# A change to a kernel

A Trainium2 kernel in Tile for eight cores. Each change is traced through the code before it is run; then its result is given, and at the end why.

## The inputs

From the reference program:

~~~python
kernel_name = 'mk_audio_tower_d1_tok_audfeat1024_r4_675259'
~~~

The reference program's inputs, by name, type and shape, before any split over the cores:

~~~text
x: bfloat16 [8, 750, 256]
L0_tok_W: bfloat16 [256, 768]
L0_tok_b: bfloat16 [256]
L0_attn_Wk: bfloat16 [256, 256]
L0_attn_Wq: bfloat16 [256, 256]
L0_attn_Wv: bfloat16 [256, 256]
L0_attn_Wp: bfloat16 [256, 256]
L0_attn_bp: bfloat16 [256]
L0_ffn_w1: bfloat16 [4, 256, 1024]
L0_ffn_b1: bfloat16 [4, 1024]
L0_ffn_w2: bfloat16 [4, 1024, 256]
L0_ffn_b2: bfloat16 [4, 256]
L0_ffn_wr: bfloat16 [256, 4]
L0_ffn_br: bfloat16 [4]
~~~

## The kernel

This version passes the check below.

~~~python
import numpy as np
import ml_dtypes
import concourse.bass as bass
import concourse.tile as tile
from concourse import mybir
from concourse.libnrt import PhysicalAddress, get_dma_mask_from_physical, logical_to_physical_core_id
BF = mybir.dt.bfloat16
F32 = mybir.dt.float32
ACT = mybir.ActivationFunctionType
ALU = mybir.AluOpType
AX = mybir.AxisListType
ENG = mybir.EngineType
T = 744
TS = [128, 128, 128, 128, 128, 104]
Q0 = [0, 384]
QN = [384, 360]
EXP_SET = "natural_log_exp_and_others"
GELU_SET = "gelu_and_others"
def input_shard_spec():
    return {"x": (("core_a", "core_b", "hbm"), None, None)}
def _consts():
    ident = np.eye(128, dtype=np.float32)
    mix = np.zeros((3, 128, 128), np.float32)
    onesp = np.zeros((3, 128, 128), np.float32)
    for k in range(3):
        for a in range(4):
            for b in range(4):
                if a != b:
                    mix[k, 32 * a, 32 * b + k] = 1.0
        for b in range(4):
            onesp[k, 0:4, 32 * b + k] = 1.0
    row0 = np.zeros((128, 128), np.float32)
    row0[0, :] = 1.0
    return np.concatenate([ident, row0, *mix, *onesp], axis=1).astype(ml_dtypes.bfloat16)
def _cf():
    p = np.arange(128)
    even = ((p % 32) < 16).astype(np.float32)
    tri = np.zeros((4, 4), np.float32)
    for e in range(4):
        for j in range(e):
            tri[e, j] = 1.0
    eps = np.full((128, 1), 1e-5, np.float32)
    hm = (p[:, None] // 16 == np.arange(8)[None, :]).astype(np.float32)
    return np.concatenate(
        [even[:, None], 1 - even[:, None], np.tile(tri.reshape(1, 16), (128, 1)), eps, hm], axis=1
    ).astype(np.float32)
def kernel(tc, ins, outs):
    nc = tc.nc
    out = outs[0]
    x = ins["x"]
    V, S, G, PE = nc.vector, nc.scalar, nc.gpsimd, nc.tensor
    cdram = nc.inline_tensor(_consts(), name="kconst_bf")
    cfdram = nc.inline_tensor(_cf(), name="kconst_f")
    with (
        tc.sbuf_pool(name="per", bufs=1) as per,
        tc.sbuf_pool(name="work", bufs=2) as work,
        tc.sbuf_pool(name="slow", bufs=1) as slow,
        tc.psum_pool(name="psS", bufs=2) as psS,
        tc.psum_pool(name="psO", bufs=1) as psO,
        tc.psum_pool(name="psM", bufs=1) as psM,
        tc.psum_pool(name="psF", bufs=2) as psF,
    ):
        cb = per.tile([128, 8, 128], BF, name="cb")
        cf = per.tile([128, 27], F32, name="cf")
        xs = per.tile([128, 6, 256], BF, name="xs")
        tw = per.tile([128, 2, 768], BF, name="tw")
        aw = per.tile([128, 4, 2, 256], BF, name="aw")
        w1 = [per.tile([128, 2, 1024], BF, name=f"w1_{e}") for e in range(4)]
        w2 = [per.tile([128, 8, 256], BF, name=f"w2_{e}") for e in range(4)]
        b1r = per.tile([32, 128], BF, name="b1r")
        b2r = per.tile([4, 256], BF, name="b2r")
        wr = per.tile([128, 2, 4], BF, name="wr")
        bb = per.tile([128, 2, 256], BF, name="bb")
        bbc = per.tile([128, 256], BF, name="bbc")
        bpb = per.tile([128, 256], BF, name="bpb")
        brb = per.tile([128, 4], BF, name="brb")
        xT = [per.tile([128, 2, 512], BF, name="xTa"), per.tile([128, 2, 384], BF, name="xTb")]
        twT = per.tile([128, 6, 256], BF, name="twT")
        awT = [per.tile([128, 2, 256], BF, name=f"awT{i}") for i in range(4)]
        h = [per.tile([128, 256], F32, name=f"h{i}") for i in range(6)]
        h2 = [per.tile([128, 256], F32, name=f"hr{i}") for i in range(6)]
        lgs = [per.tile([128, 3, 4], F32, name=f"lgs{i}") for i in range(2)]
        sels = [per.tile([128, 3, 4], F32, name=f"sels{i}") for i in range(2)]
        anchor = [per.tile([128, 1], F32, name=f"anc{i}") for i in range(2)]
        hn = [per.tile([128, 3, 256], BF, name=f"hn{i}") for i in range(2)]
        hnT = [per.tile([128, 2, 384], BF, name=f"hnT{i}") for i in range(2)]
        qT = [per.tile([128, 2, 384], BF, name=f"qT{i}") for i in range(2)]
        kM = [per.tile([128, 2, 8, 384], BF, name=f"kM{i}") for i in range(2)]
        v1 = [per.tile([128, 3, 16, 17], BF, name=f"v1_{i}") for i in range(2)]
        b1c = per.tile([128, 32], F32, name="b1c")
        gpad = per.tile([128, 32], BF, name="gpad")
        cg = per.tile([128, 256], BF, name="cg")
        dmat = per.tile([128, 3, 256], BF, name="dmat")
        y = [per.tile([128, 3, 256], BF, name=f"y{i}") for i in range(2)]
        yT = [per.tile([128, 2, 384], BF, name=f"yT{i}") for i in range(2)]
        xnT = [per.tile([128, 2, 384], BF, name=f"xnT{i}") for i in range(2)]
        gt = [per.tile([128, 3, 4], F32, name=f"gt{i}") for i in range(2)]
        gp = [per.tile([128, 4, 32], BF, name=f"gp{i}") for i in range(2)]
        ot = [per.tile([128, 3, 256], BF, name=f"ot{i}") for i in range(2)]
        hT = [[per.tile([128, 8, 384], BF, name=f"hT{e}")] for e in range(4)]
        rcs = [per.tile([128, 2, 3, 8, 1], F32, name=f"rc{i}") for i in range(2)]
        flag = [per.tile([1, 1], mybir.dt.int32, name=f"flag{i}") for i in range(2)]
        Pt = [per.tile([128, 2, 384], BF, name=f"P{i}") for i in range(8)]
        pcount = [0]
        every = per.tile([128, 7, 6, 256], BF, name="every")
        warm = per.tile([128, 512], BF, name="warm")
        V.memset(warm[:], 0.0)
        nc.sync.dma_start(xs[:, 0:2, :], x[0, 0:256, :].rearrange("(t p) d -> p t d", p=128))
        nc.scalar.dma_start(cb[:, 0:2, :], cdram[:, 0:256].rearrange("p (k c) -> p k c", c=128))
        nc.sync.dma_start(xs[:, 2:4, :], x[0, 256:512, :].rearrange("(t p) d -> p t d", p=128))
        nc.scalar.dma_start(tw[:], ins["L0_tok_W"][:, :].rearrange("(c p) d -> p c d", p=128))
        nc.scalar.dma_start(b1r[:], ins["L0_ffn_b1"][:, :].rearrange("e (m p) -> (e m) p", p=128))
        for i, n in ((0, "Wq"), (1, "Wk"), (2, "Wv"), (3, "Wp")):
            nc.sync.dma_start(aw[:, i, :, :], ins["L0_attn_" + n][:, :].rearrange("(c p) d -> p c d", p=128))
        V.memset(bb[:], 0.0)
        G.dma_start(cf[:], cfdram[:, :])
        nc.sync.dma_start(bb[0:1, 0, :], ins["L0_tok_b"][:].unsqueeze(0))
        nc.sync.dma_start(xs[:, 4, :], x[0, 512:640, :])
        nc.sync.dma_start(xs[0:110, 5, :], x[0, 640:750, :])
        nc.sync.dma_start(bb[0:1, 1, :], ins["L0_attn_bp"][:].unsqueeze(0))
        nc.sync.dma_start(bbc[:], ins["L0_tok_b"][:].unsqueeze(0).broadcast_to([128, 256]))
        nc.sync.dma_start(wr[:], ins["L0_ffn_wr"][:, :].rearrange("(c p) e -> p c e", p=128))
        nc.sync.dma_start(brb[:], ins["L0_ffn_br"][:].unsqueeze(0).broadcast_to([128, 4]))
        for e in range(4):
            nc.sync.dma_start(w1[e][:], ins["L0_ffn_w1"][e, :, :].rearrange("(c p) h -> p c h", p=128))
        nc.sync.dma_start(bpb[:], ins["L0_attn_bp"][:].unsqueeze(0).broadcast_to([128, 256]))
        nc.sync.dma_start(b2r[:], ins["L0_ffn_b2"][:, :])
        nc.sync.dma_start(cb[:, 2:8, :], cdram[:, 256:1024].rearrange("p (k c) -> p k c", c=128))
        for e in range(4):
            nc.sync.dma_start(w2[e][:], ins["L0_ffn_w2"][e, :, :].rearrange("(m p) d -> p m d", p=128))
        ident = cb[:, 0, :]
        row0 = cb[:, 1, :]
        onesc = per.tile([128, 1], BF, name="onesc")
        V.memset(onesc[:], 1.0)
        V.memset(v1[0][:, :, :, 16:17], 1.0)
        V.memset(v1[1][:, :, :, 16:17], 1.0)
        for P in Pt:
            G.memset(P[:, :, 232:384], 0.0)
        G.memset(gp[0][:], 0.0)
        G.memset(gp[1][:], 0.0)
        G.memset(ot[1][:, 2, :], 0.0)
        V.memset(rcs[0][:], 1.0)
        V.memset(rcs[1][:], 1.0)
        nhalf = per.tile([128, 3], F32, name="nhalf")
        V.memset(nhalf[:], -0.5)
        man = tc.manual_schedule(engines={ENG.Activation})
        man.__enter__()
        S.preload_act_table_set(GELU_SET)
        def big(dt=F32, n=512):
            return psS.tile([128, 2, n], dt, name="S", tag="S")
        def misc(shape, dt=F32):
            return psM.tile(shape, dt, name="m", tag="m")
        def fbank(shape, dt=F32):
            return psF.tile(shape, dt, name="f", tag="f")
        def obank(shape, dt=F32):
            return psO.tile(shape, dt, name="po", tag="po")
        def xpose_x(g):
            tl = range(0, 4) if g == 0 else range(4, 6)
            if g == 0:
                for c in range(2):
                    p = fbank([128, 512], BF)
                    for k, i in enumerate(tl):
                        PE.transpose(p[:, k * 128:k * 128 + 128], xs[:, i, c * 128:(c + 1) * 128], ident)
                    (V.tensor_copy if c == 0 else S.copy)(xT[0][:, c, :], p[:])
                V.tensor_copy(xT[1][:, :, 0:128], xT[0][:, :, 384:512])
                return
            p = misc([128, 2, 256], BF)
            for c in range(2):
                for k, i in enumerate(tl):
                    n = 128 if i < 5 else 110
                    PE.transpose(p[:, c, k * 128:k * 128 + n], xs[0:n, i, c * 128:(c + 1) * 128], ident[0:n, 0:n])
            V.tensor_copy(xT[1][:, :, 128:366], p[:, :, 0:238])
        def xpose_tw():
            for o in range(2):
                p = misc([128, 768], BF) if o == 0 else obank([128, 768], BF)
                for k in range(6):
                    PE.transpose(p[:, k * 128:(k + 1) * 128], tw[:, o, k * 128:(k + 1) * 128], ident)
                pv = p[:].rearrange("p (k o) -> p k o", k=6)
                if o == 0:
                    V.tensor_copy(twT[:, :, 0:128], pv)
                else:
                    S.copy(twT[:, 0:3, 128:256], pv[:, 0:3, :])
                    S.copy(twT[:, 3:6, 128:256], pv[:, 3:6, :])
        def xpose_aw(w, dve):
            p = big(BF, 1024)
            for m in range(2):
                for o in range(2):
                    for c in range(2):
                        PE.transpose(p[:, m, (c * 2 + o) * 128:(c * 2 + o + 1) * 128], aw[:, w + m, o, c * 128:(c + 1) * 128], ident)
            for m in range(2):
                (V.tensor_copy if dve else S.copy)(awT[w + m][:].rearrange("p c q -> p (c q)"), p[:, m, 0:512])
        lnw = {}
        def conv_tile(hf, k):
            if k == 0:
                lnw[hf] = (work.tile([128, 3, 6], F32, name="st"), work.tile([128, 3, 2], F32, name="mv"))
                if hf == 1:
                    V.memset(lnw[hf][1][:], 1.0)
            st, mv = lnw[hf]
            n = TS[3 * hf + k]
            hk = h[3 * hf + k]
            if (hf, k) in ((0, 2), (1, 0)):
                p = big()[:, 0, 0:256]
            else:
                p = fbank([128, 256])
            pk = p[0:n, :]
            if hf == 0:
                PE.matmul(pk, row0[:, 0:n], bb[:, 0, :], start=True, stop=False)
            for j in range(3):
                for c in range(2):
                    t0 = k * 128 + 3 * j
                    PE.matmul(pk, xT[hf][:, c, t0:t0 + n], twT[:, j * 2 + c, :], start=(hf == 1 and j == 0 and c == 0), stop=(j == 2 and c == 1))
            if hf == 0:
                V.bn_stats(st[0:n, k, :], pk)
                V.bn_aggr(mv[0:n, k, :], st[0:n, k, :])
                if k == 2:
                    ln1_rs(0)
                S.copy(hk[0:n, :], pk)
            else:
                V.tensor_tensor(hk[0:n, :], pk, bbc[0:n, :], op=ALU.add)
                V.bn_stats(st[0:n, k, :], hk[0:n, :])
                V.bn_aggr(mv[0:n, k, :], st[0:n, k, :])
        def ln1_rs(hf):
            mv = lnw[hf][1]
            rs = work.tile([128, 3], F32, name="rs")
            S.activation(rs[:], mv[:, :, 1], ACT.Ln, bias=cf[:, 18:19])
            S.activation(rs[:], rs[:], ACT.Exp, scale=-0.5)
            lnw[hf] = lnw[hf] + (rs,)
        def ln1(hf):
            if hf == 1:
                ln1_rs(hf)
            st, mv, rs = lnw[hf]
            for k in range(3):
                n = TS[3 * hf + k]
                V.tensor_scalar(hn[hf][0:n, k, :], h[3 * hf + k][0:n, :], mv[0:n, k, 0:1], rs[0:n, k:k + 1], op0=ALU.subtract, op1=ALU.mult)
        def xpose(dst, src, hf, psum):
            for c in range(2):
                for k in range(3):
                    n = TS[3 * hf + k]
                    PE.transpose(psum[:, c, k * 128:k * 128 + n], src[0:n, k, c * 128:(c + 1) * 128], ident[0:n, 0:n])
            V.tensor_copy(dst[:, :, 0:QN[hf]], psum[:, :, 0:QN[hf]])
        def qk(hf, hg):
            n = QN[hf]
            for w in (1, 0):
                p = fbank([128, 384])
                for c in range(2):
                    PE.matmul(p[:, 0:n], awT[w][:, c, hg * 128:(hg + 1) * 128], hnT[hf][:, c, 0:n], start=(c == 0), stop=(c == 1))
                if w == 0:
                    if hf == 0 and hg == 0:
                        S.copy(qT[hf][:, hg, 0:n], p[:, 0:n])
                    else:
                        V.tensor_copy(qT[hf][:, hg, 0:n], p[:, 0:n])
                else:
                    kk = work.tile([128, 384], BF, name="kk")
                    V.tensor_copy(kk[:, 0:n], p[:, 0:n])
                    for hl in range(8):
                        V.tensor_scalar(kM[hf][:, hg, hl, 0:n], kk[:, 0:n], cf[:, 19 + hl:20 + hl], None, op0=ALU.mult)
        def vproj(hf):
            for k in range(3):
                n = TS[3 * hf + k]
                p = fbank([128, 256])
                for c in range(2):
                    PE.matmul(p[0:n, :], hnT[hf][:, c, k * 128:k * 128 + n], awT[2][:, c, :], start=(c == 0), stop=(c == 1))
                V.tensor_copy(v1[hf][0:n, k, :, 0:16], p[0:n, :].rearrange("p (h d) -> p h d", h=16))
        UNITS = [
            [[(0, 0, 384)], [(1, 128, 256), (2, 256, 128)]],
            [[(0, 0, 360)], [(1, 0, 360)], [(2, 0, 360)], [(3, 0, 360)], [(4, 128, 232), (5, 256, 104)]],
        ]
        po_t = {}
        po_new = set()
        def unit_qk(hf, hg, pr, u):
            st = big()
            for a in range(2):
                off = 0
                for (kt, qo, n) in UNITS[hf][u]:
                    kn = TS[kt]
                    PE.matmul(
                        st[0:kn, a, off:off + n],
                        kM[kt // 3][:, hg, 2 * pr + a, (kt % 3) * 128:(kt % 3) * 128 + kn],
                        qT[hf][:, hg, qo:qo + n],
                        start=True, stop=True, skip_group_check=True,
                    )
                    off += n
            return st
        def unit_exp(hf, u, st, P):
            off = 0
            for (kt, qo, n) in UNITS[hf][u]:
                kn = TS[kt]
                S.activation(P[0:kn, :, off:off + n], st[0:kn, :, off:off + n], ACT.Exp, scale=0.25)
                if kt >= 3 * hf:
                    G.affine_select(
                        P[0:kn, :, off:off + kn], P[0:kn, :, off:off + kn],
                        pattern=[[0, 2], [1, kn]], compare_op=ALU.is_ge, fill=0.0, base=0, channel_multiplier=-1,
                    )
                off += n
        def av(hf, hg, pr, u, P):
            if (hf, hg) not in po_t:
                po_t[hf, hg] = psO.tile([128, 3, 136], F32, name="po", tag="po")
                po_new.add((hf, hg))
            po = po_t[hf, hg]
            for a in range(2):
                hl = 2 * pr + a
                off = 0
                for (kt, qo, nn) in UNITS[hf][u]:
                    kn = TS[kt]
                    for qt in range(qo // 128, 3):
                        g = hf * 3 + qt
                        c0 = off + qt * 128 - qo
                        PE.matmul(
                            po[:, qt, hl * 17:hl * 17 + 17],
                            P[0:kn, a, c0:c0 + 128],
                            v1[kt // 3][0:kn, kt % 3, hg * 8 + hl, :],
                            start=(hf, hg) in po_new, stop=(kt == g), skip_group_check=True,
                        )
                        po_new.discard((hf, hg))
                    off += nn
        def norm(hf, hg):
            po = po_t[hf, hg]
            pv = po[:].rearrange("p t (h d) -> p t h d", d=17)
            rc = rcs[hf][:, hg]
            for (a, b, n) in ([(0, 3, 128)] if hf == 0 else [(0, 2, 128), (2, 3, 104)]):
                V.reciprocal(rc[0:n, a:b], pv[0:n, a:b, :, 16:17])
                V.tensor_tensor(
                    y[hf][0:n, a:b, hg * 128:(hg + 1) * 128].rearrange("p t (h d) -> p t h d", d=16),
                    pv[0:n, a:b, :, 0:16], rc[0:n, a:b].broadcast_to([n, b - a, 8, 16]), op=ALU.mult)
        def check(hf):
            r = rcs[hf][:].rearrange("p a b c d -> p (a b c d)")
            mm = work.tile([128, 2], F32, name="mm")
            ok = work.tile([128, 2], F32, name="ok")
            bad = work.tile([128, 1], BF, name="bad")
            V.tensor_reduce(mm[:, 0:1], r, axis=AX.X, op=ALU.max)
            V.tensor_reduce(mm[:, 1:2], r, axis=AX.X, op=ALU.min)
            V.tensor_scalar(ok[:, 0:1], mm[:, 0:1], 1e20, None, op0=ALU.is_le)
            V.tensor_scalar(ok[:, 1:2], mm[:, 1:2], 1e-30, ok[:, 0:1], op0=ALU.is_ge, op1=ALU.mult)
            V.tensor_scalar(bad[:], ok[:, 1:2], -1.0, 1.0, op0=ALU.mult, op1=ALU.add)
            pf = misc([1, 1])
            PE.matmul(pf[:], bad[:], onesc[:], start=True, stop=True)
            V.tensor_copy(flag[hf][:], pf[:])
        def safe_attention(hf):
            wk = [min(384, T - 384 * b) for b in range(hf + 1)]
            with tc.For_i(0, 8, 1) as hl:
                for hg in range(2):
                    for qt in range(3):
                        g = 3 * hf + qt
                        n = TS[g]
                        st = big()
                        for b in range(hf + 1):
                            w = min(wk[b], 128 * (g + 1) - 384 * b)
                            PE.matmul(st[0:n, b, 0:w], qT[hf][:, hg, qt * 128:qt * 128 + n],
                                      kM[b][:, hg, bass.ds(hl, 1), 0:w].rearrange("p h t -> p (h t)"), start=True, stop=True)
                        nk = min(T, 128 * (g + 1))
                        sc = slow.tile([128, 768], F32, name="sc")
                        for b in range(hf + 1):
                            w = min(wk[b], nk - 384 * b)
                            V.tensor_copy(sc[0:n, 384 * b:384 * b + w], st[0:n, b, 0:w])
                        G.affine_select(sc[0:n, 128 * g:128 * g + n], sc[0:n, 128 * g:128 * g + n], pattern=[[-1, n]],
                                        compare_op=ALU.is_ge, fill=-3e38, base=0, channel_multiplier=1)
                        mx = work.tile([128, 1], F32, name="mx")
                        V.tensor_reduce(mx[0:n], sc[0:n, 0:nk], axis=AX.X, op=ALU.max)
                        V.tensor_scalar(sc[0:n, 0:nk], sc[0:n, 0:nk], mx[0:n], None, op0=ALU.subtract)
                        pq = slow.tile([128, 768], BF, name="pq")
                        S.activation(pq[0:n, 0:nk], sc[0:n, 0:nk], ACT.Exp, scale=0.25)
                        pt = psS.tile([128, 8, 128], BF, name="S", tag="S")
                        for kt in range(g + 1):
                            kn = TS[kt]
                            PE.transpose(pt[0:kn, kt, 0:n], pq[0:n, 128 * kt:128 * kt + kn], ident[0:n, 0:n])
                        ptb = slow.tile([128, 6, 128], BF, name="ptb")
                        if g == 5:
                            V.tensor_copy(ptb[:, 0:5, 0:n], pt[:, 0:5, 0:n])
                            V.tensor_copy(ptb[0:104, 5, 0:n], pt[0:104, 5, 0:n])
                        else:
                            V.tensor_copy(ptb[:, 0:g + 1, 0:n], pt[:, 0:g + 1, 0:n])
                        po = misc([128, 17])
                        for kt in range(g + 1):
                            kn = TS[kt]
                            PE.matmul(po[0:n, :], ptb[0:kn, kt, 0:n], v1[kt // 3][0:kn, kt % 3, bass.ds(hl + 8 * hg, 1), :].rearrange("p h d -> p (h d)"), start=(kt == 0), stop=(kt == g))
                        rq = work.tile([128, 1], F32, name="rq")
                        V.reciprocal(rq[0:n], po[0:n, 16:17])
                        V.tensor_scalar(y[hf][0:n, qt, bass.ds(hl * 16 + 128 * hg, 16)], po[0:n, 0:16], rq[0:n], None, op0=ALU.mult)
        def guard(hf):
            nonlocal man
            man.__exit__(None, None, None)
            rv = nc.values_load(flag[hf][:], min_val=0, max_val=128)
            with tc.If(rv != 0, preferred_fallthrough_block=False):
                S.preload_act_table_set(EXP_SET)
                safe_attention(hf)
                S.preload_act_table_set(GELU_SET)
                for c in range(2):
                    y_xpose(hf, c)
                mv, rs = proj(hf)
                xn = ln2(hf, mv, rs)
                xn_xpose(hf, xn)
            man = tc.manual_schedule(engines={ENG.Activation})
            man.__enter__()
            S.copy(anchor[hf][:], xnT[hf][:, 0, 0:1])
        def y_xpose(hf, c):
            pt = misc([128, 384], BF)
            for k in range(3):
                n = TS[3 * hf + k]
                PE.transpose(pt[:, k * 128:k * 128 + n], y[hf][0:n, k, c * 128:(c + 1) * 128], ident[0:n, 0:n])
            V.tensor_copy(yT[hf][:, c, 0:QN[hf]], pt[:, 0:QN[hf]])
        def proj(hf):
            st = work.tile([128, 3, 6], F32, name="st")
            mv = work.tile([128, 3, 2], F32, name="mv")
            rs = work.tile([128, 3], F32, name="rs")
            if hf == 1:
                V.memset(mv[:], 1.0)
            for k in range(3):
                i = 3 * hf + k
                n = TS[i]
                p = ((obank, misc, fbank)[k] if hf == 1 else fbank)([128, 256])[0:n, :]
                if hf == 0:
                    PE.matmul(p, row0[:, 0:n], bb[:, 1, :], start=True, stop=False, skip_group_check=True)
                for c in range(2):
                    PE.matmul(p, yT[hf][:, c, k * 128:k * 128 + n], awT[3][:, c, :], start=(hf == 1 and c == 0), stop=(c == 1), skip_group_check=True)
                V.tensor_tensor(h2[i][0:n, :], p, h[i][0:n, :], op=ALU.add)
                V.bn_stats(st[0:n, k, :], h2[i][0:n, :])
                V.bn_aggr(mv[0:n, k, :], st[0:n, k, :])
            return mv, rs
        def ln2(hf, mv, rs):
            G.tensor_scalar(rs[:], mv[:, :, 1], 1e-5, None, op0=ALU.add)
            G.tensor_tensor(rs[:], rs[:], nhalf[:], op=ALU.pow)
            xn = work.tile([128, 3, 256], BF, name="xn")
            for k in range(3):
                i = 3 * hf + k
                n = TS[i]
                V.tensor_scalar(xn[0:n, k, :], h2[i][0:n, :], mv[0:n, k, 0:1], rs[0:n, k:k + 1], op0=ALU.subtract, op1=ALU.mult)
            return xn
        def xn_xpose(hf, xn):
            pt = misc([128, 2, 384], BF)
            xpose(xnT[hf], xn, hf, pt)
        def router(hf):
            lg, sel = lgs[hf], sels[hf]
            if hf == 1:
                V.memset(lg[:], 0.0)
            pl = misc([128, 3, 4])
            for k in range(3):
                n = TS[3 * hf + k]
                for c in range(2):
                    PE.matmul(pl[0:n, k, :], xnT[hf][:, c, k * 128:k * 128 + n], wr[:, c, :], start=(c == 0), stop=(c == 1))
            for (a, b, n) in ([(0, 3, 128)] if hf == 0 else [(0, 2, 128), (2, 3, 104)]):
                V.tensor_tensor(lg[0:n, a:b, :], pl[0:n, a:b, :], brb[0:n].unsqueeze(1).broadcast_to([n, b - a, 4]), op=ALU.add)
            cmp = work.tile([128, 3, 4, 4], F32, name="cmp")
            eq = work.tile([128, 3, 4, 4], F32, name="eq")
            sm = work.tile([128, 3, 1], F32, name="sm")
            sl_ = work.tile([128, 3, 4], F32, name="sl_")
            lj = lg[:].unsqueeze(2).broadcast_to([128, 3, 4, 4])
            le = lg[:].unsqueeze(3).broadcast_to([128, 3, 4, 4])
            tri = cf[:, 2:18].rearrange("p (a b) -> p a b", a=4).unsqueeze(1).broadcast_to([128, 3, 4, 4])
            V.tensor_tensor(cmp[:], lj, le, op=ALU.is_gt)
            V.tensor_tensor(eq[:], lj, le, op=ALU.is_equal)
            V.tensor_tensor(eq[:], eq[:], tri, op=ALU.mult)
            V.tensor_tensor(cmp[:], cmp[:], eq[:], op=ALU.add)
            V.tensor_reduce(sel[:], cmp[:], axis=AX.X, op=ALU.add)
            V.tensor_scalar(sel[:], sel[:], 1.5, None, op0=ALU.is_lt)
            V.tensor_tensor(sl_[:], sel[:], lg[:], op=ALU.mult)
            V.tensor_reduce(sm[:], sl_[:], axis=AX.X, op=ALU.add)
            V.scalar_tensor_tensor(lg[:], lg[:], 2.0, sm[:].broadcast_to([128, 3, 4]), op0=ALU.mult, op1=ALU.subtract)
        def gates(hf):
            sel = sels[hf]
            th = work.tile([128, 3, 4], F32, name="th")
            S.activation(th[:], lgs[hf][:], ACT.Tanh, scale=0.5)
            V.tensor_scalar(th[:], th[:], 0.5, 0.5, op0=ALU.mult, op1=ALU.add)
            V.tensor_tensor(gt[hf][:], th[:], sel[:], op=ALU.mult)
            V.tensor_copy(gp[hf][:, :, 0:3], gt[hf][:].rearrange("p t e -> p e t"))
        def base(hf):
            p = misc([128, 128], BF)
            PE.transpose(p[:], gp[hf][:].rearrange("p a b -> p (a b)"), ident)
            gT = work.tile([128, 128], BF, name="gT")
            V.tensor_copy(gT[:], p[:])
            for k in range(3):
                n = TS[3 * hf + k]
                p2 = misc([128, 256])
                PE.matmul(p2[:], gT[:], dmat[:, k, :], start=True, stop=True)
                V.tensor_tensor(h2[3 * hf + k][0:n, :], p2[0:n, :], h2[3 * hf + k][0:n, :], op=ALU.add)
        def expert_consts(a, b):
            if a == 0:
                st["pc"] = misc([128, 256])
                PE.matmul(st["pc"][:], warm[:, 0:128], warm[:, 0:256], start=True, stop=False, skip_group_check=True)
            pc = st["pc"]
            for m in range(a, b):
                for e in range(4):
                    PE.matmul(pc[32 * e:32 * e + 1, :], gpad[:, e * 8 + m:e * 8 + m + 1], w2[e][:, m, :], start=False, stop=(m == 7), tile_position=(0, 32 * e), skip_group_check=True)
            if b == 8:
                V.tensor_copy(cg[:], pc[:])
        def dmats():
            for k in range(3):
                pd = misc([128, 256])
                PE.matmul(pd[:], cb[:, 2 + k, :], cg[:], start=True, stop=False)
                PE.matmul(pd[:], cb[0:4, 5 + k, :], b2r[:], start=False, stop=True)
                V.tensor_copy(dmat[:, k, :], pd[:])
        def b1prep():
            pb = misc([128, 32], BF)
            PE.transpose(pb[:], b1r[:], ident[0:32, 0:32])
            V.tensor_copy(b1c[:], pb[:])
        def ffn1(hf, e, mp):
            qn = QN[hf]
            p = big()
            for a in range(2):
                m = 2 * mp + a
                for c in range(2):
                    PE.matmul(p[:, a, 0:qn], w1[e][:, c, m * 128:(m + 1) * 128], xnT[hf][:, c, 0:qn], start=(c == 0), stop=(c == 1))
            for a in range(2):
                m = 2 * mp + a
                S.activation(hT[e][0][:, m, 0:qn], p[:, a, 0:qn], ACT.Gelu, bias=b1c[:, e * 8 + m:e * 8 + m + 1])
        def ffn2_mm(hf, e, k, bank):
            n = TS[3 * hf + k]
            p = bank([128, 256])
            for m in range(8):
                PE.matmul(p[0:n, :], hT[e][0][:, m, k * 128:k * 128 + n], w2[e][:, m, :], start=(m == 0), stop=(m == 7))
            return p
        def ffn2_add(hf, e, k, p):
            i = 3 * hf + k
            n = TS[i]
            o = h2[i][0:n, :] if e < 3 else ot[hf][0:n, k, :]
            V.scalar_tensor_tensor(o, p[0:n, :], gt[hf][0:n, k, e:e + 1], h2[i][0:n, :], op0=ALU.mult, op1=ALU.add)
        def ffn2(hf, e, k):
            ffn2_add(hf, e, k, ffn2_mm(hf, e, k, fbank))
        pw = fbank([128, 512])
        for _ in range(7):
            PE.matmul(pw[:], warm[:, 0:128], warm[:], start=True, stop=True)
        xpose_x(0)
        xpose_tw()
        xpose_aw(0, True)
        b1prep()
        S.activation(gpad[:], b1c[:], ACT.Gelu)
        S.preload_act_table_set(EXP_SET)
        conv_tile(0, 0)
        xpose_x(1)
        conv_tile(0, 1)
        conv_tile(0, 2)
        ln1(0)
        xpose_aw(2, False)
        conv_tile(1, 0)
        for c in range(2):
            p = misc([128, 384], BF) if c == 0 else obank([128, 384], BF)
            for k in range(3):
                PE.transpose(p[:, k * 128:k * 128 + 128], hn[0][:, k, c * 128:(c + 1) * 128], ident)
            (V.tensor_copy if c == 0 else S.copy)(hnT[0][:, c, :], p[:])
        qk(0, 0)
        fillers = []
        def fill(n=1):
            for _ in range(n):
                if fillers:
                    fillers.pop(0)()
        pend = []
        def flush(keep=0):
            while len(pend) > keep:
                for f in pend.pop(0):
                    f()
        def block(hf, hg, d):
            return [(hf, hg, d, u) for u in range(len(UNITS[hf]))]
        def attn(seq):
            def scores(v):
                hf, hg, d, u = v
                return [unit_qk(hf, hg, pr, u) for pr in (2 * d, 2 * d + 1)]
            sts = scores(seq[0])
            for i, (hf, hg, d, u) in enumerate(seq):
                prs = (2 * d, 2 * d + 1)
                Ps = [Pt[(pcount[0] + k) % 8] for k in range(2)]
                pcount[0] += 2
                for st, P in zip(sts, Ps):
                    unit_exp(hf, u, st, P)
                if i + 1 < len(seq):
                    sts = scores(seq[i + 1])
                flush(1)
                fill(1)
                todo = []
                pend.append(todo)
                for pr, P in zip(prs, Ps):
                    todo.append(lambda hf=hf, hg=hg, pr=pr, P=P, u=u: av(hf, hg, pr, u, P))
                if d == 1 and u == len(UNITS[hf]) - 1:
                    todo.append(lambda hf=hf, hg=hg: norm(hf, hg))
                    todo.append(lambda hf=hf, hg=hg: y_xpose(hf, hg))
                    if (hf, hg) == (0, 1):
                        todo.append(lambda hf=hf: check(hf))
        fillers += [lambda: (vproj(0), conv_tile(1, 1)), lambda: (qk(0, 1), conv_tile(1, 2)), lambda: None, lambda: None, lambda: (ln1(1), xpose(hnT[1], hn[1], 1, misc([128, 2, 384], BF))),
                    lambda: qk(1, 0), lambda: vproj(1)]
        st = {}
        def f_proj(hf):
            st["mv"] = proj(hf)
        def f_ln2(hf):
            st["xn"] = ln2(hf, *st["mv"])
            if hf == 1:
                xn_xpose(hf, st["xn"])
        fillers += [lambda: None, lambda: qk(1, 1), lambda: f_proj(0), lambda: expert_consts(0, 4), lambda: (f_ln2(0), expert_consts(4, 8)), lambda: None, lambda: None, lambda: None, lambda: xn_xpose(0, st['xn'])]
        d1 = block(1, 0, 1)
        attn(block(0, 0, 0) + block(0, 0, 1) + block(0, 1, 0) + block(0, 1, 1) + block(1, 0, 0) + d1[:3])
        S.preload_act_table_set(GELU_SET)
        guard(0)
        for k in range(3):
            n = TS[3 + k]
            V.tensor_tensor(h[3 + k][0:n, :], h[3 + k][0:n, :], bpb[0:n, :], op=ALU.add)
        for mp in range(4):
            ffn1(0, 0, mp)
        router(0)
        gates(0)
        for e in range(1, 3):
            for mp in range(4):
                ffn1(0, e, mp)
            if e == 1:
                dmats()
                base(0)
        S.preload_act_table_set(EXP_SET)
        fillers += [lambda: None] * 2
        fillers += [lambda e=e, k=k: ffn2(0, e, k) for e in range(3) for k in range(3)]
        attn(d1[3:] + block(1, 1, 0) + block(1, 1, 1))
        flush()
        f_proj(1)
        check(1)
        f_ln2(1)
        S.preload_act_table_set(GELU_SET)
        for mp in range(4):
            ffn1(0, 3, mp)
        fill(99)
        pl = [ffn2_mm(0, 3, k, (fbank, fbank, obank)[k]) for k in range(3)]
        guard(1)
        for k in range(3):
            ffn2_add(0, 3, k, pl[k])
        for mp in range(4):
            ffn1(1, 0, mp)
        router(1)
        gates(1)
        base(1)
        for e in range(1, 4):
            for mp in range(4):
                ffn1(1, e, mp)
                if e < 3 and mp < 3:
                    ffn2(1, e - 1, mp)
                if e == 3 and mp in (1, 3):
                    ffn2(1, 2, mp // 2)
        ffn2(1, 3, 0)
        ffn2(1, 3, 1)
        ffn2(1, 2, 2)
        ffn2(1, 3, 2)
        man.__exit__(None, None, None)
        parts = [(0, 0, 3), (1, 0, 1), (1, 1, 2), (1, 2, 3)]
        def root_of(arm):
            base = arm.logical - arm.logical % 8
            return logical_to_physical_core_id(base, arm.node_id_4, trn_type="TRN2")
        with tc.collective(replica_groups=[list(range(8))], shared_outs=[every[:]], sems=len(parts)) as cc:
            for arm in tc.SwitchCoreId([ENG.Pool, ENG.SP, ENG.Activation], n=512):
                rank = arm.logical % 8
                dst = root_of(arm)
                if rank != 0:
                    pa = PhysicalAddress.from_phys(dst, node_id=arm.node_id_4)
                    mask = get_dma_mask_from_physical(arm.pa.phys, dst)
                    for i, (hf, a, b) in enumerate(parts):
                        cc.remote_dma(
                            every[:, rank - 1, 3 * hf + a:3 * hf + b, :].rearrange("p t d -> p (t d)"),
                            ot[hf][:, a:b, :].rearrange("p t d -> p (t d)"),
                            remote_sem=cc.sems[i], pid=pa.pnc, routing_id=pa.rid, dma_engine_mask=mask)
                else:
                    cc.wait_entry_barrier(synchronizes=[every[:]])
                    total = sum(
                        get_dma_mask_from_physical(
                            logical_to_physical_core_id(arm.logical + r, arm.node_id_4, trn_type="TRN2"), dst).bit_count()
                        for r in range(1, 8))
                    for i, (hf, a, b) in enumerate(parts):
                        for t in range(a, b):
                            g = 3 * hf + t
                            n = TS[g]
                            nc.scalar.dma_start(out[0, g * 128:g * 128 + n, :], ot[hf][0:n, t, :])
                        cc.wait_inc(cc.sems[i], total, acquire=[every[:, :, 3 * hf + a:3 * hf + b, :]])
                        for t in range(a, b):
                            g = 3 * hf + t
                            n = TS[g]
                            nc.sync.dma_start(out[1:8, g * 128:g * 128 + n, :].rearrange("r p d -> p r d"), every[0:n, :, g, :])
~~~

## The check

Each version is built for the chip and then run in the instruction-level simulator with its race detector on. The run must end, and the outputs must be finite and agree with the reference within bounds. A version can fail by a data race, a semaphore race, a deadlock, NaN or inf, wrong values, a read of memory that it has not written, or a refusal by the build. The simulator fills memory that was never written with NaN and refuses most reads of bytes that still belong to an earlier tile. Tile gives a tile its slot at its first write; tiles of one tag take their slots in the order in which the code first writes them, while other ready work may be reordered; a deadlock over slots is found when the kernel is built.

## Change 1, to the kernel above

~~~diff
--- before.py
+++ after.py
@@ -391,7 +391,10 @@
                 xn_xpose(hf, xn)
             man = tc.manual_schedule(engines={ENG.Activation})
             man.__enter__()
-            S.copy(anchor[hf][:], xnT[hf][:, 0, 0:1])
+            if hf == 0:
+                S.copy(anchor[hf][:], xnT[hf][:, 0, 0:1])
+            else:
+                S.copy(ot[0][:, 1:3, 0], xnT[hf][:, 0, 0:2])
         def y_xpose(hf, c):
             pt = misc([128, 384], BF)
             for k in range(3):
~~~

### Trace

1. The diff has one hunk, in `guard`. For `hf == 0` the line `S.copy(anchor[hf][:], xnT[hf][:, 0, 0:1])` stays. For `hf == 1` the ScalarE copy now reads `xnT[1][:, 0, 0:2]` and writes `ot[0][:, 1:3, 0]`. It touches SBUF only: `ot[0]` ([128, 3, 256] bf16) gains a writer, and `anchor[1]` loses its only one. No PSUM bank, pool tag, explicit semaphore or loop bound changes.

2. Shapes and legality. The destination keeps 128 partitions, then 2 elements at step 256 (element offsets 256 and 512 of a 768-element row), then drops the last axis. The source is 128 partitions by 2 adjacent elements. Both are [128, 2]. Both are bf16 at even byte addresses (destination offsets 512 and 1024 bytes), which satisfies the element alignment rule in the Trainium skill's SBUF page. Offset 512 is inside the 768-element row, so nothing runs past the tensor. The partition axis is dim 0. ScalarE may read and write SBUF. Legal.

3. Are the source bytes written? `xn_xpose(1, ...)` ends in `V.tensor_copy(dst[:, :, 0:QN[hf]], ...)` with `QN[1] = 360`, so columns 0 and 1 on all 128 partitions are written. `f_ln2(1)` calls it because `if hf == 1: xn_xpose(...)`, before `guard(1)`. The transposes for k = 0 use n = 128, so those two columns come from real rows. The `If` body may write `xnT[1]` again, and the copy follows it in the code, as before. The read is covered and finite.

4. Does the copy destroy a result in `ot[0]`? The writers of `ot[0]` need listing. The memset is `G.memset(ot[1][:, 2, :], 0.0)`, which is the other tile. `ffn2_add` picks `h2[i]` for `e < 3` and `ot[hf]` only for e = 3. The fillers run `ffn2(0, e, k)` with e in 0..2, so they write `h2`. Expert 3 of half 0 is split: `pl = [ffn2_mm(0, 3, k, ...)]` runs before `guard(1)`, but that writes PSUM only. The writes to `ot[0]` come from `ffn2_add(0, 3, k, pl[k])`, placed after `guard(1)`. So nothing valid is in `ot[0]` when the copy lands.

5. Are the two junk columns all replaced? For k = 0, `ot[0][0:128, 0, :]` is written, disjoint from the copy. For k = 1, `ot[0][0:128, 1, :]` covers element 256 on every partition, since `TS[1] = 128`. For k = 2, `TS[2] = 128` again and element 512 is covered. No short tile of 104 rows is in half 0, so no partition keeps the junk.

6. Is the overwrite ordered behind the copy? Copy on ScalarE and `V.scalar_tensor_tensor` on VectorE write the same bytes of one tile, a write after write that Tile records from the tile's access history and guards with a semaphore. Neither access is in a critical section. The later readers, `cc.remote_dma` and `nc.scalar.dma_start(out...)`, depend on the `ffn2_add` writes, and so come after both. No race.

7. Does the new edge close a cycle? `ffn2_add(0, 3, 1)` and `(0, 3, 2)` now wait for the copy, holding an `f` bank and the `po` bank meanwhile. The copy waits for `xnT[1]`; the Gelus of `ffn1(0, 3, mp)`, ahead of it in the code, use tag `S`. The writer of `xnT[1]` used tag `m` in `f_ln2(1)`, earlier. The safe path uses `S`, `m` and, through `proj(1)`, one each of `po`, `m` and `f`. Those tiles sit inside the `If` exactly as they did, ahead of the adds in the code; the copy only adds delay on adds that already followed the branch. The copy itself takes no PSUM slot. Everything it waits for precedes it, and nothing it waits for needs the adds. No cycle.

8. What of `anchor[1]`? It is created but never written or read now. A slot comes at first write, so it takes none, and nothing reads it. The list comprehension still builds; no printed line asks for its use.

9. Did the old copy order something that is lost? Its read of `xnT[hf]` on ScalarE is kept at the same place, so the following Gelus stand behind the same wait.

10. Weighing: the riskiest access is the copy into live output tile `ot[0]`. It is closed by `ffn2_add(0, 3, k, pl[k])` after `guard(1)`, which rewrites full rows on all 128 partitions under a tracked dependency. The forecast is a pass.

Verdict before the run: it passes the check (chance of passing: 94 in 100).

### Result

The version deadlocked.

~~~text
concourse.bass_interp.DeadlockException: Deadlock detected!
Tile po_2077 (needed by I-1860, BassTileConditionalBlock from kernel.py::383) is waiting for a slot of tag 'po' (without tag= or offset=, a tile's tag is its name) of pool 'psO' (bufs=1); all of that tag's slots are held by po_1836.
If the tiles on a line above must be live at the same time, raise bufs= for their tag or give some of them another tag.
Core 0, ins I-2111, InstTensorCopy from kernel.py::397 deadlocked waiting for instruction I-2108, InstTensorCopy from kernel.py::240 to complete in instruction I-2111
Core 0, ins I-2113, InstTensorScalarPtr from kernel.py::518 deadlocked waiting for instruction I-2111, InstTensorCopy from kernel.py::397 to complete in instruction I-2113
Core 0, ins I-2114, InstTensorScalarPtr from kernel.py::518 deadlocked waiting for instruction I-2111, InstTensorCopy from kernel.py::397 to complete in instruction I-2114
Core 0, ins I-2116, InstMatmult from kernel.py::504 deadlocked waiting for instruction I-2108, InstTensorCopy from kernel.py::240 to complete in instruction I-2116
Core 0, ins I-2116, InstMatmult from kernel.py::504 deadlocked waiting for instruction I-2043, InstMatmult from kernel.py::365 to start in instruction I-2116
Core 0, ins I-2117, InstMatmult from kernel.py::504 deadlocked waiting for instruction I-2108, InstTensorCopy from kernel.py::240 to complete in instruction I-2117
Core 0, ins I-2117, InstMatmult from kernel.py::504 deadlocked waiting for instruction I-2116, InstMatmult from kernel.py::504 to start in instruction I-2117
Core 0, ins I-2117, InstMatmult from kernel.py::504 deadlocked waiting for instruction I-2043, InstMatmult from kernel.py::365 to start in instruction I-2117
Core 0, ins I-2118, InstMatmult from kernel.py::504 deadlocked waiting fo
~~~

## Trying a fix

The message says the block at kernel.py::383, the `If` of `guard(1)`, needs `po_2077` while `po_1836` holds the only `po` slot. From the code, `po_1836` is `pl[2]`, taken by `obank` before the guard; `proj(1)` inside the block asks for `po` again. `pl[2]` is freed by `ffn2_add(0, 3, 2)`, which formerly could run ahead of the block. The new line `S.copy(ot[0][:, 1:3, 0], ...)`, I-2111, waits for I-2108, the `xnT[1]` write, and adds I-2113 and I-2114 wait for I-2111. The block therefore waits for itself. The message's tail is cut. A repair must finish every read of `pl` before the block, yet overwrite `ot[0]` after the copy. Summing into `h2` first frees `po` and both `f` banks; moving the adds whole would let the copy spoil results.

~~~diff
--- before.py
+++ after.py
@@ -617,7 +617,9 @@
         fill(99)
         pl = [ffn2_mm(0, 3, k, (fbank, fbank, obank)[k]) for k in range(3)]
+        for k in range(3):
+            V.scalar_tensor_tensor(h2[k][:], pl[k][:], gt[0][:, k, 3:4], h2[k][:], op0=ALU.mult, op1=ALU.add)
         guard(1)
         for k in range(3):
-            ffn2_add(0, 3, k, pl[k])
+            V.tensor_copy(ot[0][:, k, :], h2[k][:])
         for mp in range(4):
             ffn1(1, 0, mp)
~~~

The sums into `h2[0]` to `h2[2]` depend on nothing in the second `If`, so all three PSUM tiles can be released before it. Only SBUF copies wait behind the ScalarE copy, and they replace both junk columns on 128 partitions. Half 0 has no short tile, no later code reads those `h2` tiles, and rounding to bf16 still happens once. No tile is added. The remaining risk is a second fault hidden by the deadlock, such as the unused `anchor[1]`; it looks small. Chance of passing: 93 in 100.

The patched version passed the check.

The run confirms that the `po` cycle is gone and no second fault shows in the check; nothing was run on a chip. The patch cures the fault, keeps the new `S.copy` and gives up the direct write of `ot[0]`. "must finish every read of `pl`" is too strong: as long as the block asks for `po`, `pl[2]` must release `po`, and `pl[0]` alone can free an `f` slot. "Only SBUF copies wait" is false: ScalarE's later Gelus do too.

## Why change 1 failed

An `If` is scheduled as one unit, so each slot that it needs has to be released by work that does not depend on it. The build message shows it: what waits for the `po` slot is the whole `BassTileConditionalBlock`, and `psO` has one slot. The dependencies come from the operands in the code.

In the passing kernel the adds touch `ot[0]`, `h2[0]` to `h2[2]` and `gt[0]`, none of which the second branch writes. They could therefore be ordered ahead of it, although the code places them after `guard(1)`.

The build stops while the instructions are being ordered, so no program exists and nothing reaches a chip.

The trace in hindsight. Step 7 went wrong. It saw the adds "holding an `f` bank and the `po` bank meanwhile" and that the safe path takes `po` through `proj(1)`, then closed with "the copy only adds delay on adds that already followed the branch" and "nothing it waits for needs the adds".

Place in the code was taken for order. Listing the operands of `ffn2_add(0, 3, k, pl[k])` would have shown that the adds were free to precede the branch, and the single `po` slot that the k = 2 add had to. Step 6 had already found the edge from copy to add, and step 3 the one from branch to copy; neither was chained with the slot.

Step 10's forecast rests on step 7. Step 5 holds and bounds the edge: the k = 0 add is disjoint from the copy. The patched version passes with the copy still writing `ot[0]`, because the sums now go to `h2` and release PSUM without waiting for it.

To carry over. When a change adds a dependency from an `If` body to later work, list the pool slots that this later work must release, and check whether the body needs a slot of the same tag that no other work can free; code order does not show that the work already ran after the branch.
